# Graph network layers with adjacency products and cosine attention, split fp16 matmuls

A Trainium2 kernel in raw Bass, and a series of changes to it. Each change is traced through the code, then its result is given.

The kernel runs six passes over a 4096 x 4096 adjacency; each pass takes eight row groups of 512 rows in eight chunks. In every pass but attention the sync queue loads chunks into a four-slot `ring`, the scalar engine writes the fp16 high part to `ahi`, the vector engine writes the remainder to `alo`, and the tensor engine multiplies them with the features, which `mov` holds as a high and a low half, summing in `acc`. Stages for the previous row group (evacuation, normalisation and the weight product in `small`) are placed between chunks by the `PLACES` and `ATT_PLACES` tables, and the sync queue issues the DMA transposes into `hT` between its loads. Pass 2 is attention on cosine similarities. Semaphore counts computed by `at`, `chunk_no` and `exp_no` order all engines and DMA queues.

## The inputs

The reference program's inputs, by name, type and shape:

~~~text
x: float32 [4096, 256]
adj: float32 [4096, 4096]
L0_gnn_W: float32 [256, 256]
L1_gnn_weight: float32 [256, 256]
L1_gnn_bias: float32 [256]
L2_gnn_W: float32 [256, 256]
L2_gnn_b: float32 [256]
L3_gnn_W1: float32 [512, 256]
L3_gnn_W2: float32 [512, 256]
~~~

## The kernel

This version passes the check below. Parts that the changes do not touch are left out, as marked.

~~~python
from contextlib import ExitStack
import concourse.bass as bass
import numpy as np
from concourse import mybir
N = 4096
F = 256
P = 128
NB = N // P
GB = 4
NG = NB // GB
NC = NB // GB
GR = GB * P
FB = F // P
LO = F + 8
MW = 2 * LO
LN_EPS = 1e-5
ADJ_EPS = 1e-8
NORM_EPS = 1e-8
TINY = 1.2e-38
ADJ_SCALE = 256.0
W_SCALE = 64.0
P_SCALE = 4096.0
GN_SCALE = 64.0
OWN = 5
WARM = [60, 60]
LEAD = 3
HALF = GB // 2
NH = NB // HALF
NUMS = 3
PRE = -1
ATT = 2
TURNED = 4
def build(nc, x, adj_t, w0, wg, bias_g, w2, bias_2, w3a, w3b, sent, out):
    f32, f16 = mybir.dt.float32, mybir.dt.float16
    ALU, ACT = mybir.AluOpType, mybir.ActivationFunctionType
    ctx = ExitStack()
    with ctx:
        def sb(name, shape, dt):
            return ctx.enter_context(nc.sbuf_tensor(name, shape, dt))
        def pb(name, shape, dt):
            return ctx.enter_context(nc.psum_tensor(name, shape, dt))
        def sem(name):
            return ctx.enter_context(nc.semaphore(name))
# ... lines 44 to 57 left out
        adj = sb("adj", [P, 2, GB, GR], f32)
        ahi = sb("ahi", [P, 2, GB, GR], f16)
        alo = sb("alo", [P, 2, GB, GR], f16)
        expo = sb("expo", [P, 4, HALF * GR], f32)
        nums = sb("nums", [P, NUMS, GR], f32)
        ring = [adj[:, i, :, :].rearrange("p b n -> p (b n)") for i in range(2)]\
            + [expo[:, 2 * i:2 * i + 2, :].rearrange("p b n -> p (b n)") for i in range(2)]
        ev = sb("ev", [P, GB, F + 1], f32)
        o = sb("o", [P, GB, F], f32)
        oT = o[:, :, :].rearrange("p b n -> p (b n)").rearrange("p (f n) -> p f n", f=FB)
        squares = o[:, :, :].rearrange("p b n -> p (b n)").bitcast(f16).rearrange("p (b n) -> p b n", b=2 * GB)
        hsp = sb("hsp", [P, GB, 2, F], f16)
        o2 = nums[:, 0:2, :].rearrange("p b n -> p (b n)").rearrange("p (b n) -> p b n", b=GB)
        hsp2 = ev[:, :, :].rearrange("p b n -> p (b n)")[:, 0:GB * F].bitcast(f16)\
            .rearrange("p (b s n) -> p b s n", s=2, b=GB)
        own = sb("own", [P, GB, F], f32)
        hT = sb("hT", [P, GB * 2 * FB, P], f16)
        hTq = hT[:, :, :].rearrange("p (b q) n -> p q b n", q=2 * FB)
        bg = sb("bg", [P, F], f32)
        b2 = sb("b2", [P, F], f32)
        ident = sb("ident", [P, P], f16)
        ident32 = sb("ident32", [P, P], f32)
        diag = sb("diag", [P, NB], f32)
# ... lines 81 to 88 left out
        nmean = sb("nmean", [P, 2, GB], f32)
        shift = sb("shift", [P, 2, GB], f32)
        rowc = sb("rowc", [P, GB], f32)
        rowm = sb("rowm", [P, GB], f32)
        rowp = sb("rowp", [P, GB], f32)
        rden = sb("rden", [P, GB], f32)
        ssq = sb("ssq", [P, GB], f32)
        ssqc = sb("ssqc", [P, GB], f32)
        rnorm = sb("rnorm", [P, GB], f32)
        acc = pb("acc", [P, GB, GR], f32)
        psT = pb("psT", [P, 2, 2 * FB, P], f16)
        psW = pb("psW", [P, 2 * F], f32)
        psS = pb("psS", [P, 2, GR], f32)
        psT2 = psS[:, 0, :].bitcast(f16).rearrange("p (b q n) -> p b q n", b=2, q=2 * FB)
        psX = psT[:, :, :, :].rearrange("p b q n -> p (b q n)").bitcast(f32)
        w0_loaded = sem("w0_loaded")
        w_loaded = sem("w_loaded")
        b_loaded = sem("b_loaded")
        diag_loaded = sem("diag_loaded")
# ... lines 108 to 134 left out
        row_ready = sem("row_ready")
        rowp_ready = sem("rowp_ready")
        dinv_ready = sem("dinv_ready")
        den_ready = sem("den_ready")
        scaled = sem("scaled")
        preact = sem("preact")
        x_ready = sem("x_ready")
        stats_ready = sem("stats_ready")
        passed = sem("passed")
        turning = sem("turning")
        mv_ready = sem("mv_ready")
        var_ready = sem("var_ready")
        rstd_ready = sem("rstd_ready")
        shift_ready = sem("shift_ready")
        normed = sem("normed")
        h_hi = sem("h_hi")
        h_ready = sem("h_ready")
        h_turned = sem("h_turned")
        hT_kept = sem("hT_kept")
# ... lines 154 to 164 left out
        ALL = [0, 1, 2, 3, 4, 5]
        NORM = [PRE, 1, 2, 3]
        TURN = [1, 2, 3]
        SMALL = [PRE, 1, 2, 3, 4]
        SELF = [0, 1]
        RES = [1, 2, 3, 5]
        SCALED = [1, 2, 3]
        DIRECT = [3, 4]
        MOVE = [PRE, 0, 1, 2, 3, 4]
        def at(passes, p, g, per=1, k=1):
            return (g + NG * passes.index(p)) * per + k
        CROSS = [1, 3, 5]
        PLAIN = [0, 1, 3, 4, 5]
        def chunk_no(p, g, c):
            return (g + NG * PLAIN.index(p)) * NC + c
        def computed(g, j):
            return j >= GB * g
        def turned(g, j):
            return GB if j < GB * g else (j - GB * g if j < GB * (g + 1) else 0)
        def is_sent(g, H):
            return H >= NH // NC * (g + 1)
        def exp_no(g, j):
            return sum(NB - GB * h for h in range(g)) + j - GB * g + 1
        def sent_no(g, H):
            return sum(is_sent(a, b) and b % 4 == H % 4 and (a, b) <= (g, H) for a in range(NG) for b in range(NH))
# ... lines 190 to 192 left out
        def exp_slot_free(eng, g, H):
            g, H = (g, H - 4) if H >= 4 else (g - 1, H - 4 + NH)
            if g < 0:
                eng.wait_ge(split_ready, chunk_no(ATT - 1, NG - 1, NC - 2 + H % 4 // 2) + 1)
                return
            if computed(g, HALF * H):
# ... lines 199 to 203 left out
        def exp_of(j):
            return expo[:, j // HALF % 4, j % HALF * GR:(j % HALF + 1) * GR]
# ... lines 206 to 209 left out
        def small_bank(p, b):
            if p == TURNED:
                return (psW[:, :], psX, psS[:, 0, :], psS[:, 1, :])[b]
            if p == PRE:
                bank = (psW[:, :], psS[:, 1, :])[b // 2]
            elif p == 3:
                bank = psS[:, b // 2, :]
            else:
                bank = (psW[:, :], psX)[b // 2]
            return bank[:, (b % 2) * F:(b % 2 + 1) * F]
        block = ctx.enter_context(nc.Block())
        @block.sync
        def _(sp):
            def load_x(q):
                sp.dma_start(xres[:, GB * q:GB * (q + 1), :].rearrange("p b n -> p (b n)"),
                             x[q * P:(q + 1) * P, :]).then_inc(x_loaded[q], 16)
            def load(p, g, c, first=False):
                if not first:
                    q, h, e = (p, g, c - 4) if c >= 4 else ((p, g - 1, c + 4) if not isinstance(g, int) or g > 0
                                                            else (p - 1, NG - 1, c + 4))
                    if q == ATT:
                        sp.wait_ge(num_ready, h * NB + (GB * (c + 7) if c < 2 else GB * (c + 5)))
                    else:
                        sp.wait_ge(split_ready, chunk_no(q, h, e) + 1)
                row = g * (NC * P) + c * P
                sp.dma_start(ring[c % 4], adj_t[bass.ds(row, P), :]).then_inc(adj_loaded[c % 4], 16)
            def store(g):
                sp.wait_ge(x_ready, at(RES, 5, g))
                sp.dma_start(out[bass.ds(g * GR, GR), :].rearrange("(b p) n -> p b n", p=P),
                             xres[:, bass.ds(g * GB, GB), :]).then_inc(stored, 16)
            def load_others():
                for src, dst in zip([wg, w2, w3a, w3b], wraw[1:]):
                    sp.dma_start(dst, src).then_inc(w_loaded, 16)
                with nc.allow_non_contiguous_dma(reason="the diagonal's elements lie apart"):
                    row = GB * GR
                    for r in range(GB):
                        src = bass.AP(adj_t.tensor, r * (GR + P), [[row + 1, P], [(NC + 1) * P * row, NG]])
                        sp.dma_start(diag[:, :].rearrange("p (q r) -> p q r", r=GB)[:, :, r], src)\
                            .then_inc(diag_loaded, 16)
                sp.dma_start(bg[:, :], bias_g[0:1, :].to_broadcast([P, F])).then_inc(b_loaded, 16)
                sp.dma_start(b2[:, :], bias_2[0:1, :].to_broadcast([P, F])).then_inc(b_loaded, 16)
            def turn_h(p, g):
                sp.wait_ge(h_ready, at(SMALL, p, g))
                sp.wait_ge(small_ready, at(SMALL, p, g - 1, 2, 2))
                sp.sem_inc(turning, 1)
                sp.dma_start_transpose(hT[:, :, :], hsp[:, :, :, :].rearrange("p b s n -> p (b s n)"))\
                    .then_inc(hT_landed, 16)
            def turn_gn(g):
                sp.wait_ge(gn_ready, at([1], 1, g, GB, GB))
                sp.sem_inc(turning, 1)
                sp.dma_start_transpose(gnT[:, bass.ds(g * GB * 2 * FB, GB * 2 * FB), :],
                                       hsp[:, :, :, :].rearrange("p b s n -> p (b s n)")).then_inc(gnT_landed, 16)
            def group(p, g, first=False, turned_rows=None):
                for c in range(2 if first else 0, NC):
                    load(p, g, c, first=first and c < 4)
                    if turned_rows is not None and c == 0:
                        turn_h(*turned_rows)
                    if turned_rows is not None and turned_rows[0] == 1 and c == 3:
                        turn_gn(turned_rows[1])
                    if first and c == 3:
                        load_others()
                    if p == 5 and c == 5 and not isinstance(g, int):
                        store(g - 1)
            def send(g, H):
                sp.wait_ge(exp_ready, exp_no(g, HALF * H + HALF - 1))
                k = H % 2 * HALF
                rows = sent_rows(g, H // 2)
                to = sent[rows:rows + 2 * P, k * GR // 2:(k + HALF) * GR // 2]
                for e in range(2):
                    sp.dma_start(to[e * P:(e + 1) * P, :].rearrange("p (b n) -> p b n", b=HALF),
                                 expo[:, H % 4, :].rearrange("p (b n) -> p b n", b=HALF)[:, :, e * GR // 2:(e + 1) * GR // 2])\
                        .then_inc(exp_sent[H % 4], 16)
            def att_half(g, H):
                c = H // 2
                if g == 0 and H < 4:
                    sp.wait_ge(split_ready, chunk_no(ATT - 1, NG - 1, NC - 4 + c) + 1)
                else:
                    sp.wait_ge(num_ready, g * NB + HALF * (H - 3))
                row = (g * NC + c) * P
                cols = slice(H % 2 * HALF * GR, (H % 2 + 1) * HALF * GR)
                sp.dma_start(adj[:, c % 2, H % 2 * HALF:(H % 2 + 1) * HALF, :].rearrange("p b n -> p (b n)"),
                             adj_t[row:row + P, cols]).then_inc(half_loaded[H % 4], 16)
                if not computed(g, HALF * H):
                    exp_slot_free(sp, g, H)
                    for a in range(2):
                        sp.wait_ge(exp_sent[(2 * g + a) % 4], 32 * sent_no(c, 2 * g + a))
                    rows = sent_rows(c, g) + H % 2 * P
                    sp.dma_start(expo[:, H % 4, :], sent[rows:rows + P, :]).then_inc(exp_back[H % 4], 16)
# ... lines 298 to 304 left out
                load_x(q)
            for p in range(6):
                if p == ATT:
                    for g in range(NG):
                        for H in range(NH):
                            before = (g, H - 4) if H >= 4 else (g - 1, H - 4 + NH)
                            if before[0] >= 0 and is_sent(*before):
                                send(*before)
                            att_half(g, H)
                            if g == 0 and H == 1:
                                turn_h(1, NG - 2)
                            elif g == 0 and H == 3:
                                turn_gn(NG - 2)
                            elif g == 0 and H == 8:
                                turn_h(1, NG - 1)
                            elif g == 0 and H == 12:
                                turn_gn(NG - 1)
                            elif g > 0 and H == 11:
                                turn_h(ATT, g - 1)
                elif p in (1, 3):
                    group(p, 0)
                    group(p, 1, turned_rows=(ATT, NG - 1) if p == 3 else None)
                    with sp.Fori(2, NG) as g:
                        group(p, g, turned_rows=(p, g - 2))
                elif p == TURNED:
                    group(p, 0, turned_rows=(3, NG - 2))
                    group(p, 1, turned_rows=(3, NG - 1))
                    with sp.Fori(2, NG) as g:
                        group(p, g)
                else:
                    group(p, 0, first=p == 0)
                    with sp.Fori(1, NG) as g:
                        group(p, g)
            for b in range(GB):
                sp.wait_ge(x_ready, at(RES, 5, NG - 1, 1, b + 1))
                row = (NG - 1) * GR + b * P
                sp.dma_start(out[row:row + P, :], xres[:, (NG - 1) * GB + b, :]).then_inc(stored, 16)
            sp.wait_ge(stored, 16 * (NG - 1 + GB))
        @block.gpsimd
        def _(pool):
            nc.gpsimd.memset(ident[:, :], 0.0).then_inc(ident_zero, 1)
            nc.gpsimd.memset(neghalf[:, :], -0.5).then_inc(const_ready, 1)
            nc.gpsimd.memset(ident32[:, :], 0.0).then_inc(ident_zero, 1)
            pool.wait_ge(ident_zero, 2)
            nc.gpsimd.affine_select(out=ident32[:, :], in_=ident32[:, :], compare_op=ALU.not_equal, fill=1.0,
                                    base=0, pattern=[[-1, P]], channel_multiplier=1).then_inc(const_ready, 1)
            nc.gpsimd.affine_select(out=ident[:, :], in_=ident[:, :], compare_op=ALU.not_equal, fill=1.0,
                                    base=0, pattern=[[-1, P]], channel_multiplier=1).then_inc(const_ready, 1)
            pool.wait_ge(const_ready, 3)
            def rstd_of(p, g, u=0):
                pool.wait_ge(var_ready, at(NORM, p, g, 2, 2))
                nc.gpsimd.tensor_tensor(out=rstd[:, u, :], in0=vare[:, u, :], in1=neghalf[:, 0:GB], op=ALU.pow)\
                    .then_inc(rstd_ready, 1)
                pool.wait_ge(rstd_ready, at(NORM, p, g))
                nc.gpsimd.tensor_tensor(out=shift[:, u, :], in0=nmean[:, u, :], in1=rstd[:, u, :], op=ALU.mult)\
                    .then_inc(shift_ready, 1)
            def tail(p, g):
                if p in SELF:
                    pool.wait_ge(mov_ready, at(MOVE, p - 1, g, GB, GB))
                    if not (isinstance(g, int) and p == 0):
                        pool.wait_ge(sum_ready, at(SELF, p, g, 1, 0))
                    pool.wait_ge(split_ready, chunk_no(p, g, OWN) + 1)
                    rows = mov[p % 2][:, bass.ds(g * GB, GB), :]
                    nc.gpsimd.tensor_tensor(out=own[:, :, :], in0=rows[:, :, 0:F], in1=rows[:, :, LO:LO + F], op=ALU.add)\
                        .then_inc(own_ready, 1)
                if p == 0:
                    pool.wait_ge(row_ready, at([0], p, g, 2, 2))
                    nc.gpsimd.tensor_tensor(out=rowp[:, :], in0=rowc[:, :], in1=neghalf[:, 0:GB], op=ALU.pow)\
                        .then_inc(rowp_ready, 1)
                if p in NORM:
                    rstd_of(p, g)
                if p == 1:
                    for r in range(2):
                        pool.wait_ge(ssqc_ready, at([1], p, g, 2, r + 1))
                        nc.gpsimd.tensor_tensor(out=rnorm[:, 2 * r:2 * r + 2], in0=ssqc[:, 2 * r:2 * r + 2],
                                                in1=neghalf[:, 0:2], op=ALU.pow).then_inc(rnorm_ready, 1)
            with pool.Fori(0, NG, 2) as g:
                rstd_of(PRE, g, 0)
                rstd_of(PRE, g + 1, 1)
            pool.wait_ge(diag_one, 1)
            nc.gpsimd.tensor_tensor(out=d[:, :], in0=diag[:, :], in1=neghalf[:, :], op=ALU.pow).then_inc(d_ready, 1)
            for p in [0, 1, 2, 3]:
                if p == 0:
                    tail(0, 0)
                    with pool.Fori(1, NG) as g:
                        tail(p, g)
                else:
                    with pool.Fori(0, NG) as g:
                        tail(p, g)
        @block.tensor
        def _(pe):
            def product(p, g, c, b, k, first, last):
                jb = GB * c + k
                m = mov[p % 2]
                cols = slice(b * P, (b + 1) * P)
                hi, lo = ahi[:, c % 2, k, cols], alo[:, c % 2, k, cols]
                if p in CROSS:
                    both = m[:, jb, :].rearrange("p (s n) -> p s n", s=2)[:, :, 0:F]
                    nc.tensor.matmul(acc[:, b, :].rearrange("p (s n) -> p s n", s=2), hi, both, start=first, stop=False)
                    return nc.tensor.matmul(acc[:, b, 0:F], lo, m[:, jb, 0:F], start=False, stop=last)
                n = F + 2
                nc.tensor.matmul(acc[:, b, 0:n], hi, m[:, jb, 0:n], start=first, stop=False)
                nc.tensor.matmul(acc[:, b, 0:F], hi, m[:, jb, LO:LO + F], start=False, stop=False)
                return nc.tensor.matmul(acc[:, b, 0:n], lo, m[:, jb, 0:n], start=False, stop=last)
            def product_turned(g, c, f, k, first, last):
                m = mov[TURNED % 2][:, GB * c + k, :]
                hi, lo = m[:, f * P:(f + 1) * P], m[:, LO + f * P:LO + (f + 1) * P]
                nc.tensor.matmul(acc[:, f, :], hi, ahi[:, c % 2, k, :], start=first, stop=False)
                nc.tensor.matmul(acc[:, f, :], hi, alo[:, c % 2, k, :], start=False, stop=False)
                return nc.tensor.matmul(acc[:, f, :], lo, ahi[:, c % 2, k, :], start=False, stop=last)
            def turned_group(g, tp, tg):
                for c in range(NC):
                    pe.wait_ge(split_ready, chunk_no(TURNED, g, c) + 1)
                    moving_there(TURNED, g, c)
                    for b in range(GB):
                        f = b // (GB // FB)
                        half = range(b % (GB // FB) * FB, b % (GB // FB) * FB + FB)
                        if c == 0 and half[0] == 0:
                            if isinstance(g, int) and g == 0:
                                pe.wait_ge(ev_ready, at(ALL, TURNED - 1, NG - 1, GB, f + 1))
                            else:
                                pe.wait_ge(ev_ready, at(ALL, TURNED, g - 1, GB, GB // FB * (f + 1)))
                        for k in half:
                            last = product_turned(g, c, f, k, c == 0 and k == 0, c == NC - 1 and k == GB - 1)
# ... lines 429 to 434 left out
            def bank_free(p, g, b):
                if isinstance(g, int) and g == 0:
                    if p == TURNED + 1:
                        pe.wait_ge(ev_ready, at(ALL, TURNED, NG - 1, GB, min(GB // FB * (b + 1), GB)))
                    elif p > 0:
                        pe.wait_ge(ev_ready, at(ALL, p - 1, NG - 1, GB, b + 1))
                else:
                    pe.wait_ge(ev_ready, at(ALL, p, g - 1, GB, b + 1))
            def turn(g, r):
                pe.wait_ge(h_ready, at(SMALL, PRE, g))
                if g > 0:
                    pe.wait_ge(hT_kept, 2 * (g - 1) + r + 1)
# ... lines 447 to 453 left out
            def small(p, g, r):
                whi, wlo = weights_of[p]
                if p == TURNED:
                    pe.wait_ge(h_ready, at(SMALL, p, g))
                elif p == PRE:
                    pe.wait_ge(hT_kept, 2 * g + r + 1)
                else:
                    pe.wait_ge(hT_landed, 16 * at(TURN, p, g))
                if not isinstance(g, int) or g > 0:
                    pe.wait_ge(mov_ready, at(MOVE, p, g - 1, GB, 2 * r + 2))
                    if p == 1:
                        pe.wait_ge(gn_ready, at([1], p, g - 1, GB, GB))
                elif p > PRE:
                    pe.wait_ge(mov_ready, at(MOVE, p - 1, NG - 1, GB, 4))
                    if p == 2:
                        pe.wait_ge(gn_ready, at([1], 1, NG - 1, GB, 4))
                if p == 3:
                    for h in range(FB):
# ... lines 472 to 479 left out
                for b in (2 * r, 2 * r + 1):
                    to = small_bank(p, b)
                    for f in range(FB):
# ... lines 483 to 485 left out
                        last = nc.tensor.matmul(to, lo, whi[:, f, :], start=False, stop=f == FB - 1)
                last.then_inc(small_ready, 1)
            def step(name, p, g):
                if name == "W0W1":
# ... lines 490 to 494 left out
                elif name == "W0":
                    small(p, g, 0)
                elif name == "W1":
                    small(p, g, 1)
            PLACES = {(5, 1): "W0W1"}
            START_PLACES = {(0, 0): [("W0", 1)], (0, 1): [("W1", 1)], (0, 2): [("T0T1", 2)], (0, 3): [("W0", 2)],
                            (1, 0): [("W1", 2), ("T0T1", 3)], (1, 1): [("W0", 3)], (1, 2): [("W1", 3)]}
            for q in range(4, NC):
                for i, name in enumerate(["T0T1", "W0", "W1"]):
                    START_PLACES[q - 2, i] = [(name, q)]
            ATT_PLACES = [{14: "W0W1"}, {23: "W0W1"}]
            def moving_there(p, g, c):
                if isinstance(g, int) and g == 0:
                    pe.wait_ge(mov_ready, at(MOVE, p - 1, c, GB, 4))
            def group(p, g, tp, tg):
                for c in range(NC):
                    pe.wait_ge(split_ready, chunk_no(p, g, c) + 1)
                    moving_there(p, g, c)
                    for b in range(GB):
                        if c == 0:
                            bank_free(p, g, b)
                        for k in range(GB):
                            last = product(p, g, c, b, k, c == 0 and k == 0, c == NC - 1 and k == GB - 1)
                        if c == NC - 1:
                            last.then_inc(acc_ready, 1)
                        elif b == GB - 1:
                            last.then_inc(chunk_done, 1)
                        if tp in SMALL and tp != PRE and (c, b) in PLACES:
                            step(PLACES[c, b], tp, tg)
                        if tp == PRE:
                            for name, q in START_PLACES.get((c, b), []):
                                step(name, PRE, q)
            def similarity(g, j):
# ... lines 528 to 544 left out
                H = j // HALF
# ... lines 546 to 551 left out
            def cosines(g, j):
                if g == 0 and j % GB == 0:
                    pe.wait_ge(gnT_landed, 16 * at([1], 1, j // GB))
                k = turned(g, j)
                rows = slice(g * GB + k, (g + 1) * GB)
# ... lines 557 to 612 left out
        def _(act):
            act.dma_start(xres[:, 0:GB, :].rearrange("p b n -> p (b n)"), x[0:P, :]).then_inc(x_loaded[0], 16)
            act.dma_start(wraw[0], w0).then_inc(w0_loaded, 16)
            def hi_of_weights(part, loaded, count):
                act.wait_ge(loaded, count)
                nc.scalar.activation(wsp[:, 0, part], shared[:, part], ACT.Copy, scale=W_SCALE).then_inc(w_hi, 1)
            def split(p, g, c):
                act.wait_ge(adj_loaded[c % 4], at(PLAIN, p, g, 16 * NC // 4, (c // 4 + 1) * 16))
                first = isinstance(g, int) and g == 0
                if c >= 2:
                    act.wait_ge(chunk_done, at(PLAIN, p, g, NC - 1, c - 1))
                elif not (first and p == 0):
                    if c == 1:
                        act.wait_ge(acc_ready, at(ALL, p, g, GB, 0))
                    elif first and p == ATT + 1:
                        act.wait_ge(block_done, (NB - 1) * (NG - 1) + NB - GB)
                    else:
                        act.wait_ge(chunk_done, at(PLAIN, p, g, NC - 1, 0))
                nc.scalar.activation(ahi[:, c % 2, :, :].rearrange("p b n -> p (b n)"), ring[c % 4], ACT.Copy,
                                     scale=ADJ_SCALE)\
                    .then_inc(split_hi, 1)
# ... lines 634 to 639 left out
            def o_used(p, g):
# ... lines 641 to 644 left out
                else:
                    act.wait_ge(h_ready, at(SMALL, p, g))
            def evacuate(p, g):
                if p == TURNED:
# ... lines 649 to 656 left out
                for b in range(GB):
# ... lines 658 to 661 left out
                    else:
                        nc.scalar.activation(ev[:, b, :], acc[:, b, 0:F + 1], ACT.Copy,
                                             scale=1.0 if p == ATT else 1.0 / ADJ_SCALE).then_inc(ev_ready, 1)
            def blocks(g, b, n=1):
                return bass.ds(g * GB + b, n)
            def hi_of_t(p, g):
                act.wait_ge(sum_ready, at(SELF, p, g))
                act.wait_ge(d_ready, 1)
                for b in range(GB):
                    nc.scalar.activation(mov[1][:, blocks(g, b), 0:F], o[:, b, :], ACT.Copy, scale=d[:, blocks(g, b)])\
                        .then_inc(mov_hi, 1)
            def hi_of_h(p, g):
                o, hsp, u = work(p, g)
                if p == TURNED:
                    act.wait_ge(ev_ready, at(ALL, p, g, GB, GB))
                    q, e = (p - 1, NG - 1) if isinstance(g, int) and g == 0 else (p, g - 1)
                    act.wait_ge(small_ready, at(SMALL, q, e, 2, 2))
                    for f in range(FB):
                        nc.scalar.activation(hTq[:, f, :, :], oT[:, f, :].rearrange("p (b n) -> p b n", n=P), ACT.Relu)\
                            .then_inc(h_hi, GB // FB)
                    return
                act.wait_ge(shift_ready, at(NORM, p, g))
                if p == PRE:
                    if g >= 2:
                        act.wait_ge(h_turned, 2 * (g - 2) + 2)
                elif not isinstance(g, int) or g > 0:
                    if p == 1:
                        act.wait_ge(gnT_landed, 16 * at([1], p, g - 1))
                    else:
                        act.wait_ge(hT_landed, 16 * at(TURN, p, g - 1))
                elif p == 1:
                    act.wait_ge(h_turned, 2 * NG)
                elif p == 2:
                    act.wait_ge(gnT_landed, 16 * NG)
                else:
                    act.wait_ge(hT_landed, 16 * at(TURN, p - 1, NG - 1))
                for b in range(GB):
                    nc.scalar.activation(hsp[:, b, 0, :], xres[:, blocks(g, b), :].rearrange("p a n -> p (a n)"),
                                         ACT.Relu, bias=shift[:, u, b:b + 1], scale=rstd[:, u, b:b + 1])\
                        .then_inc(h_hi, 1)
            def keep_hT(g, r):
                act.wait_ge(h_turned, 2 * g + r + 1)
                if g > 0:
                    act.wait_ge(small_ready, 2 * (g - 1) + r + 1)
                nc.scalar.activation(hT[:, 2 * r * 2 * FB:2 * (r + 1) * 2 * FB, :],
                                     (psT2 if r == 1 else psT)[:, :, :, :].rearrange("p b q n -> p (b q) n"), ACT.Copy)\
                    .then_inc(hT_kept, 1)
            def small_out(p, b):
                return small_bank(p, b)[:, -F:]
            def hi_of_small(p, g, r):
                act.wait_ge(small_ready, at(SMALL, p, g, 2, r + 1))
                if p == 3:
                    nc.scalar.activation(directT[:, bass.ds(g * FB, FB), 2 * P * r:2 * P * (r + 1)],
                                         (psW[:, :], psX)[r].rearrange("p (f n) -> p f n", f=FB), ACT.Copy,
                                         scale=1.0 / W_SCALE)\
                        .then_inc(direct_ready, 2)
                for b in (2 * r, 2 * r + 1):
                    if p == TURNED:
                        nc.scalar.activation(direct[:, blocks(g, b), :], small_bank(p, b)[:, 0:F], ACT.Copy, scale=1.0 / W_SCALE)\
                            .then_inc(direct_ready, 1)
                    if p == 1:
                        nc.scalar.activation(squares[:, b, :], small_out(p, b), ACT.Square, scale=1.0 / W_SCALE,
                                             accum_out=ssq[:, b:b + 1]).then_inc(ssq_ready, 1)
                    nc.scalar.activation(mov[(p + 1) % 2][:, blocks(g, b), 0:F], small_out(p, b), ACT.Copy,
                                         scale=dinv_w[:, blocks(g, b)] if p == 2 else 1.0 / W_SCALE)\
                        .then_inc(mov_hi, 1)
            def hi_of_gn(p, g, r):
                act.wait_ge(rnorm_ready, at([1], p, g, 2, r + 1))
                act.wait_ge(mov_ready, at(MOVE, p, g, GB, 2 * r + 2))
                act.wait_ge(hT_landed, 16 * at(TURN, p, g))
                for b in (2 * r, 2 * r + 1):
                    nc.scalar.activation(hsp[:, b, 0, :], small_out(p, b), ACT.Copy, scale=rnorm[:, b:b + 1])\
                        .then_inc(gn_hi, 1)
            def stage(name, p, g):
                if name == "ev":
                    evacuate(p, g)
                elif name == "h":
                    if p == 0:
                        hi_of_t(p, g)
                    elif p in SMALL:
                        hi_of_h(p, g)
                elif p in SMALL and name in ("W0", "W1"):
                    hi_of_small(p, g, int(name[1]))
                elif p == 1 and name in ("n0", "n1"):
                    hi_of_gn(p, g, int(name[1]))
            PLACES = {0: ["ev"], 4: ["h"], 6: ["W0", "W1"], 7: ["n0", "n1"]}
            ATT_PLACES = [{2: ["ev"], 10: ["h"], 15: ["W0"], 16: ["W1"], 18: ["n0"], 19: ["n1"]},
                          {2: ["ev"], 17: ["h"], 26: ["W0"], 27: ["W1"]}]
            def group(p, g, tp, tg):
                for c in range(NC):
                    split(p, g, c)
                    for name in PLACES.get(c, []):
                        stage(name, tp, tg)
            def exponential(g, j):
                H = j // HALF
                if j % HALF == 0:
                    exp_slot_free(act, g, H)
                act.wait_ge(sim_ready, g * NB + j + 1)
                first = turned(g, j) * P
                nc.scalar.activation(exp_of(j)[:, first:], psS[:, j % 2, first:], ACT.Exp,
                                     scale=1.0 / (GN_SCALE * GN_SCALE)).then_inc(exp_ready, 1)
            def hi_of_numerators(g, j):
                n = g * NB + j
# ... lines 765 to 769 left out
                elif n >= 2 * GB:
                    if (n - 2 * GB) % NB == NB - 1:
                        act.wait_ge(acc_ready, at(ALL, ATT, g, GB, 0))
                    else:
                        before = n - 2 * GB
# ... lines 775 to 800 left out
            for p in range(6):
                if p == ATT:
                    act.wait_ge(dinv_ready, 2 * NG)
                    for g in range(NG):
                        att_group(g, *((ATT, g - 1) if g else (1, NG - 1)))
                    hi_of_numerators(NG - 1, NB - 1)
                else:
                    if p > 0:
                        group(p, 0, p - 1, NG - 1)
                    with act.Fori(1, NG) as g:
                        group(p, g, p, g - 1)
            stage("ev", 5, NG - 1)
        @block.vector
        def _(dve):
            for i in range(2):
                nc.vector.memset(mov[i][:, :, F:LO], 1.0).then_inc(ones_ready, 1)
            def blocks(g, b, n=1):
                return bass.ds(g * GB + b, n)
            def split(p, g, c):
                dve.wait_ge(split_hi, chunk_no(p, g, c) + 1)
                nc.vector.scalar_tensor_tensor(alo[:, c % 2, :, :].rearrange("p b n -> p (b n)"),
                                               ring[c % 4], ADJ_SCALE,
                                               ahi[:, c % 2, :, :].rearrange("p b n -> p (b n)"),
                                               ALU.mult, ALU.subtract).then_inc(split_ready, 1)
# ... lines 825 to 828 left out
            def add_direct(g):
                before = (TURNED - 1, NG - 1) if isinstance(g, int) and g == 0 else (TURNED, g - 1)
                dve.wait_ge(h_ready, at(SMALL, *before))
                dve.wait_ge(direct_ready, at(DIRECT, TURNED - 1, g, GB, GB))
                for f in range(FB):
                    dve.wait_ge(acc_ready, at(ALL, TURNED, g, GB, GB // FB * (f + 1)))
                    nc.vector.scalar_tensor_tensor(oT[:, f, :], acc[:, f, :], 1.0 / ADJ_SCALE,
                                                   directT[:, bass.ds(g * FB + f, 1), :].rearrange("p a n -> p (a n)"),
                                                   ALU.mult, ALU.add).then_inc(ev_ready, GB // FB)
            def epilogue(p, g):
# ... lines 839 to 841 left out
                if p in SELF:
# ... lines 843 to 845 left out
                    if p == 0:
                        nc.vector.tensor_scalar(rowm[:, :], ev[:, :, F], 0.0, None, ALU.is_gt)\
                            .then_inc(row_ready, 1)
                        nc.vector.tensor_scalar(rowc[:, :], ev[:, :, F], TINY, None, ALU.max).then_inc(row_ready, 1)
                    dve.wait_ge(sum_ready, at(SELF, p, g))
                if p == 0:
# ... lines 852 to 856 left out
                elif p == 2:
                    nc.vector.reciprocal(rden[:, :], ev[:, :, F]).then_inc(den_ready, 1)
                    dve.wait_ge(den_ready, at([2], p, g))
                    for b in range(GB):
# ... lines 861 to 880 left out
            def norm_stats(p, g):
# ... lines 882 to 892 left out
                for b in range(GB):
                    nc.vector.bn_aggr(mv[:, u, b, :], stats[:, b, :]).then_inc(mv_ready, 1)
                dve.wait_ge(mv_ready, at(NORM, p, g, GB, GB))
                nc.vector.tensor_scalar(nmean[:, u, :], mv[:, u, :, 0], -1.0, None, ALU.mult).then_inc(var_ready, 1)
                nc.vector.tensor_scalar(vare[:, u, :], mv[:, u, :, 1], LN_EPS, None, ALU.add).then_inc(var_ready, 1)
            def normalise(p, g):
                o, _, u = work(p, g)
# ... lines 900 to 904 left out
            def lo_of_h(p, g):
                o, hsp, _ = work(p, g)
                if p in NORM:
                    dve.wait_ge(normed, at(NORM, p, g, GB, GB))
                dve.wait_ge(h_hi, at(SMALL, p, g, GB, GB))
                if p == TURNED:
                    for f in range(FB):
                        last = nc.vector.scalar_tensor_tensor(hTq[:, FB + f, :, :],
                                                              oT[:, f, :].rearrange("p (b n) -> p b n", n=P), 0.0,
                                                              hTq[:, f, :, :], ALU.max, ALU.subtract)
                    last.then_inc(h_ready, 1)
                    return
                nc.vector.scalar_tensor_tensor(hsp[:, :, 1, :], o[:, :, :], 0.0, hsp[:, :, 0, :],
                                               ALU.max, ALU.subtract).then_inc(h_ready, 1)
            def lo_of_t(p, g):
                for b in range(GB):
# ... lines 921 to 927 left out
                nc.vector.scalar_tensor_tensor(dinv_w[:, blocks(g, 0, GB)], rowp[:, :], 1.0 / W_SCALE, rowm[:, :],
                                               ALU.mult, ALU.mult).then_inc(dinv_ready, 1)
            def small_out(p, b):
                return small_bank(p, b)[:, -F:]
            def lo_of_small(p, g, r):
                for b in (2 * r, 2 * r + 1):
                    dve.wait_ge(mov_hi, at(MOVE, p, g, GB, b + 1 if p == TURNED else 2 * r + 2))
                    m = mov[(p + 1) % 2]
                    nc.vector.scalar_tensor_tensor(m[:, blocks(g, b), LO:LO + F], small_out(p, b),
# ... lines 937 to 943 left out
            def lo_of_gn(p, g, r):
                for b in (2 * r, 2 * r + 1):
                    dve.wait_ge(gn_hi, at([1], p, g, GB, 2 * r + 2))
                    nc.vector.scalar_tensor_tensor(hsp[:, b, 1, :], small_out(p, b), rnorm[:, b:b + 1],
                                                   hsp[:, b, 0, :], ALU.mult, ALU.subtract).then_inc(gn_ready, 1)
            def stage(name, p, g):
                if name == "ev" and p in CROSS:
                    for b in range(GB):
                        add_cross(p, g, b)
                elif name == "ev" and p == TURNED:
                    add_direct(g)
                elif name == "epi":
                    epilogue(p, g)
                elif name == "x" and p in RES:
                    residual(p, g)
                elif name == "norm" and p in NORM:
                    normalise(p, g)
                elif name == "stats" and p in NORM:
                    norm_stats(p, g)
                elif name == "h":
                    if p == 0:
                        lo_of_t(p, g)
                    elif p in SMALL:
                        lo_of_h(p, g)
                elif p in SMALL and name == "W0":
                    if p == 1:
                        guard_norm(p, g, 0)
                    lo_of_small(p, g, 0)
                elif p in SMALL and name == "W1":
                    if p == 1:
                        guard_norm(p, g, 1)
                    lo_of_small(p, g, 1)
                elif p == 1 and name in ("n0", "n1"):
                    lo_of_gn(p, g, int(name[1]))
            PLACES = {0: ["ev"], 1: ["epi"], 2: ["x", "stats"], 3: ["norm"], 4: ["h"], 6: ["W0", "W1"], 7: ["n0", "n1"]}
            ATT_PLACES = [{2: ["ev"], 4: ["epi"], 6: ["x"], 7: ["stats"], 9: ["norm"], 10: ["h"], 15: ["W0"], 16: ["W1"],
                           18: ["n0"], 19: ["n1"]},
                          {4: ["epi"], 8: ["x"], 11: ["stats"], 14: ["norm"], 17: ["h"], 26: ["W0"], 27: ["W1"]}]
            def group(p, g, tp, tg):
                for c in range(NC):
                    split(p, g, c)
                    for name in PLACES.get(c, []):
                        stage(name, tp, tg)
            def numerators(g, j):
                n, H = g * NB + j, j // HALF
                if j % HALF == 0:
                    dve.wait_ge(half_loaded[H % 4], 16 * (g * NH // 4 + H // 4 + 1))
# ... lines 991 to 1043 left out
            dve.wait_ge(diag_loaded, 16 * GB)
            nc.vector.tensor_scalar(diag[:, :], diag[:, :], 1.0, None, ALU.add).then_inc(diag_one, 1)
            dve.wait_ge(b_loaded, 32)
            for p in range(6):
# ... lines 1048 to 1066 left out
def kernel(x, adj, L0_gnn_W, L1_gnn_weight, L1_gnn_bias, L2_gnn_W, L2_gnn_b, L3_gnn_W1, L3_gnn_W2):
    import concourse.bacc as bacc
    from concourse.bass_utils import run_bass_kernel_spmd
    def rows_on_partitions(w):
        return w.reshape(-1, P, w.shape[1]).transpose(1, 0, 2)
    def halves(w):
        return rows_on_partitions(np.concatenate([w[:F], w[F:]], axis=1))
# ... lines 1074 to 1086 left out
    for name, a in arrays.items():
        arrays[name] = np.ascontiguousarray(a)
        aps[name] = nc.dram_tensor(f"in_{name}", a.shape, mybir.dt.from_np(a.dtype), kind="ExternalInput").ap()
    out = nc.dram_tensor("out", (N, F), mybir.dt.float32, kind="ExternalOutput").ap()
    sent = nc.dram_tensor("sent", (NC * (NC - 1) * P, 2 * GR), mybir.dt.float32, kind="Internal").ap()
# ... lines 1092 to 1095 left out
~~~

## The check

Each version is built for the chip and then run in the instruction-level simulator with its race detector on. The run must end, and the outputs must be finite and agree with the reference within bounds. A version can fail by a data race (a PSUM bank conflict among them), a semaphore race, a deadlock, NaN or inf, wrong values, a read of memory that it has not written, or a refusal by the build. The simulator fills memory that was never written with NaN and refuses most reads of bytes that still belong to an earlier tile.

## Change 1, to the kernel above

~~~diff
--- before.py
+++ after.py
@@ -402,7 +402,7 @@
                     both = m[:, jb, :].rearrange("p (s n) -> p s n", s=2)[:, :, 0:F]
                     nc.tensor.matmul(acc[:, b, :].rearrange("p (s n) -> p s n", s=2), hi, both, start=first, stop=False)
                     return nc.tensor.matmul(acc[:, b, 0:F], lo, m[:, jb, 0:F], start=False, stop=last)
-                n = F + 2
+                n = LO
                 nc.tensor.matmul(acc[:, b, 0:n], hi, m[:, jb, 0:n], start=first, stop=False)
                 nc.tensor.matmul(acc[:, b, 0:F], hi, m[:, jb, LO:LO + F], start=False, stop=False)
                 return nc.tensor.matmul(acc[:, b, 0:n], lo, m[:, jb, 0:n], start=False, stop=last)
@@ -706,6 +706,18 @@
                 nc.scalar.activation(hT[:, 2 * r * 2 * FB:2 * (r + 1) * 2 * FB, :],
                                      (psT2 if r == 1 else psT)[:, :, :, :].rearrange("p b q n -> p (b q) n"), ACT.Copy)\
                     .then_inc(hT_kept, 1)
+            def turn_h(p, g):
+                act.wait_ge(h_ready, at(SMALL, p, g))
+                if not isinstance(g, int) or g > 0:
+                    act.wait_ge(small_ready, at(SMALL, p, g - 1, 2, 2))
+                else:
+                    act.wait_ge(small_ready, at(SMALL, SMALL[SMALL.index(p) - 1], NG - 1, 2, 2))
+                act.dma_start_transpose(hT[:, :, :], hsp[:, :, :, :].rearrange("p b s n -> p (b s n)"))\
+                    .then_inc(hT_landed, 16)
+            def turn_gn(g):
+                act.wait_ge(gn_ready, at([1], 1, g, GB, GB))
+                act.dma_start_transpose(gnT[:, bass.ds(g * GB * 2 * FB, GB * 2 * FB), :],
+                                        hsp[:, :, :, :].rearrange("p b s n -> p (b s n)")).then_inc(gnT_landed, 16)
             def small_out(p, b):
                 return small_bank(p, b)[:, -F:]
             def hi_of_small(p, g, r):
~~~

The change widens two of the matmuls that `product` issues for passes outside `CROSS` from `F + 2` to `LO` columns, and defines `turn_h` and `turn_gn` on the scalar queue without calling them. Two things are to be checked: whether columns `F` to `LO` of `mov` are all written before those matmuls read them, and whether the wider output stays within the part of `acc` that the passes leave free for it.

`nc.vector.memset(mov[i][:, :, F:LO], 1.0).then_inc(ones_ready, 1)` runs for both `mov` buffers and fills columns 256 to 263 of every row block. The old width read two of those columns and the new width reads all eight. One instruction writes them, and its increment fires on completion, so any ordering that covered columns 256 and 257 covers the other six.

`acc` is `[P, GB, GR]` in fp32, so `acc[:, b, :]` is 512 x 4 = 2048 bytes, which is one PSUM bank. An output of 264 columns stays in that bank. The Trainium skill's page on PSUM states that a group's first matmul clears the bits of the whole bank, so columns 258 to 263 start fresh and sum finite products with 1.0. The evacuation reads `acc[:, b, 0:F + 1]`, which ends before them. Pass 1 is in `CROSS`: after `bank_free` its first matmul overwrites all 512 columns.

The added `turn_h` and `turn_gn` are Python definitions; uncalled, they put nothing on the scalar queue.

Verdict: it passes the check.

Result: the version passed the check.

## Change 2, on top of change 1

~~~diff
--- before.py
+++ after.py
@@ -11,7 +11,7 @@
 NC = NB // GB
 GR = GB * P
 FB = F // P
-LO = F + 8
+LO = F + 2
 MW = 2 * LO
 LN_EPS = 1e-5
 ADJ_EPS = 1e-8
@@ -65,7 +65,6 @@
         ev = sb("ev", [P, GB, F + 1], f32)
         o = sb("o", [P, GB, F], f32)
         oT = o[:, :, :].rearrange("p b n -> p (b n)").rearrange("p (f n) -> p f n", f=FB)
-        squares = o[:, :, :].rearrange("p b n -> p (b n)").bitcast(f16).rearrange("p (b n) -> p b n", b=2 * GB)
         hsp = sb("hsp", [P, GB, 2, F], f16)
         o2 = nums[:, 0:2, :].rearrange("p b n -> p (b n)").rearrange("p (b n) -> p b n", b=GB)
         hsp2 = ev[:, :, :].rearrange("p b n -> p (b n)")[:, 0:GB * F].bitcast(f16)\
@@ -95,6 +94,7 @@
         ssq = sb("ssq", [P, GB], f32)
         ssqc = sb("ssqc", [P, GB], f32)
         rnorm = sb("rnorm", [P, GB], f32)
+        junk = sb("junk", [P, GB, F], f16)
         acc = pb("acc", [P, GB, GR], f32)
         psT = pb("psT", [P, 2, 2 * FB, P], f16)
         psW = pb("psW", [P, 2 * F], f32)
@@ -141,7 +141,6 @@
         x_ready = sem("x_ready")
         stats_ready = sem("stats_ready")
         passed = sem("passed")
-        turning = sem("turning")
         mv_ready = sem("mv_ready")
         var_ready = sem("var_ready")
         rstd_ready = sem("rstd_ready")
@@ -248,24 +247,9 @@
                             .then_inc(diag_loaded, 16)
                 sp.dma_start(bg[:, :], bias_g[0:1, :].to_broadcast([P, F])).then_inc(b_loaded, 16)
                 sp.dma_start(b2[:, :], bias_2[0:1, :].to_broadcast([P, F])).then_inc(b_loaded, 16)
-            def turn_h(p, g):
-                sp.wait_ge(h_ready, at(SMALL, p, g))
-                sp.wait_ge(small_ready, at(SMALL, p, g - 1, 2, 2))
-                sp.sem_inc(turning, 1)
-                sp.dma_start_transpose(hT[:, :, :], hsp[:, :, :, :].rearrange("p b s n -> p (b s n)"))\
-                    .then_inc(hT_landed, 16)
-            def turn_gn(g):
-                sp.wait_ge(gn_ready, at([1], 1, g, GB, GB))
-                sp.sem_inc(turning, 1)
-                sp.dma_start_transpose(gnT[:, bass.ds(g * GB * 2 * FB, GB * 2 * FB), :],
-                                       hsp[:, :, :, :].rearrange("p b s n -> p (b s n)")).then_inc(gnT_landed, 16)
-            def group(p, g, first=False, turned_rows=None):
+            def group(p, g, first=False):
                 for c in range(2 if first else 0, NC):
                     load(p, g, c, first=first and c < 4)
-                    if turned_rows is not None and c == 0:
-                        turn_h(*turned_rows)
-                    if turned_rows is not None and turned_rows[0] == 1 and c == 3:
-                        turn_gn(turned_rows[1])
                     if first and c == 3:
                         load_others()
                     if p == 5 and c == 5 and not isinstance(g, int):
@@ -311,26 +295,6 @@
                             if before[0] >= 0 and is_sent(*before):
                                 send(*before)
                             att_half(g, H)
-                            if g == 0 and H == 1:
-                                turn_h(1, NG - 2)
-                            elif g == 0 and H == 3:
-                                turn_gn(NG - 2)
-                            elif g == 0 and H == 8:
-                                turn_h(1, NG - 1)
-                            elif g == 0 and H == 12:
-                                turn_gn(NG - 1)
-                            elif g > 0 and H == 11:
-                                turn_h(ATT, g - 1)
-                elif p in (1, 3):
-                    group(p, 0)
-                    group(p, 1, turned_rows=(ATT, NG - 1) if p == 3 else None)
-                    with sp.Fori(2, NG) as g:
-                        group(p, g, turned_rows=(p, g - 2))
-                elif p == TURNED:
-                    group(p, 0, turned_rows=(3, NG - 2))
-                    group(p, 1, turned_rows=(3, NG - 1))
-                    with sp.Fori(2, NG) as g:
-                        group(p, g)
                 else:
                     group(p, 0, first=p == 0)
                     with sp.Fori(1, NG) as g:
@@ -732,7 +696,7 @@
                         nc.scalar.activation(direct[:, blocks(g, b), :], small_bank(p, b)[:, 0:F], ACT.Copy, scale=1.0 / W_SCALE)\
                             .then_inc(direct_ready, 1)
                     if p == 1:
-                        nc.scalar.activation(squares[:, b, :], small_out(p, b), ACT.Square, scale=1.0 / W_SCALE,
+                        nc.scalar.activation(junk[:, b, :], small_out(p, b), ACT.Square, scale=1.0 / W_SCALE,
                                              accum_out=ssq[:, b:b + 1]).then_inc(ssq_ready, 1)
                     nc.scalar.activation(mov[(p + 1) % 2][:, blocks(g, b), 0:F], small_out(p, b), ACT.Copy,
                                          scale=dinv_w[:, blocks(g, b)] if p == 2 else 1.0 / W_SCALE)\
@@ -752,13 +716,18 @@
                         hi_of_t(p, g)
                     elif p in SMALL:
                         hi_of_h(p, g)
+                elif name == "T":
+                    if p in TURN:
+                        turn_h(p, g)
                 elif p in SMALL and name in ("W0", "W1"):
                     hi_of_small(p, g, int(name[1]))
                 elif p == 1 and name in ("n0", "n1"):
                     hi_of_gn(p, g, int(name[1]))
-            PLACES = {0: ["ev"], 4: ["h"], 6: ["W0", "W1"], 7: ["n0", "n1"]}
-            ATT_PLACES = [{2: ["ev"], 10: ["h"], 15: ["W0"], 16: ["W1"], 18: ["n0"], 19: ["n1"]},
-                          {2: ["ev"], 17: ["h"], 26: ["W0"], 27: ["W1"]}]
+                elif p == 1 and name == "G":
+                    turn_gn(g)
+            PLACES = {0: ["ev"], 4: ["h"], 5: ["T"], 6: ["W0", "W1"], 7: ["n0", "n1", "G"]}
+            ATT_PLACES = [{2: ["ev"], 10: ["h"], 11: ["T"], 15: ["W0"], 16: ["W1"], 18: ["n0"], 19: ["n1"], 21: ["G"]},
+                          {2: ["ev"], 17: ["h"], 18: ["T"], 26: ["W0"], 27: ["W1"]}]
             def group(p, g, tp, tg):
                 for c in range(NC):
                     split(p, g, c)
@@ -819,8 +788,12 @@
                 else:
                     if p > 0:
                         group(p, 0, p - 1, NG - 1)
-                    with act.Fori(1, NG) as g:
-                        group(p, g, p, g - 1)
+                    if p in TURN:
+                        for g in range(1, NG):
+                            group(p, g, p, g - 1)
+                    else:
+                        with act.Fori(1, NG) as g:
+                            group(p, g, p, g - 1)
             stage("ev", 5, NG - 1)
         @block.vector
         def _(dve):
~~~

The change moves the transposes from the sync queue to the scalar queue, unrolls its loops in passes 1 and 3, shrinks `LO`, replaces `squares` by `junk` and drops `turning`. Two things are to be checked: whether each transpose is issued once, after all that `turn_h` and `turn_gn` await can arrive, and whether the `mov` layout stays consistent for all readers at the new `LO`.

On the scalar queue `T` follows `h`. Pass 1 issues `turn_h(1, 0..6)`, `att_group` issues `turn_h(1, 7)` and `turn_h(2, 0..6)`, pass 3 issues `turn_h(2, 7)` and `turn_h(3, 0..6)`, and pass 4 issues `turn_h(3, 7)`. These 24 transposes bring `hT_landed` to 384, the last count in `small`: 16 * (7 + 16 + 1). `G` gives eight more, 128 on `gnT_landed`.

`h_ready` needs `normed`, from the vector engine's earlier `norm`, and `h_hi`, from the scalar engine's own `h`. The `small_ready` count was already awaited in the preceding row group's `hi_of_small`. `gn_ready` needs `gn_hi`, raised by `n0` and `n1` ahead of `G`. All transposes leave from one queue, so the Trainium skill's DMA rule against two transposing streams is kept.

With `LO` = 258, `MW` is 516. The memset fills columns 256 and 257; the low half lies at 258:514. `CROSS` splits the row into halves of 258 and reads 256 of each, `n = LO` reads 0:258, and `product_turned` and `own` start from `LO`. Every printed reader follows the same constant.

Verdict: it passes the check.

Result: the version passed the check.

## Change 3, on top of change 2

~~~diff
--- before.py
+++ after.py
@@ -788,12 +788,8 @@
                 else:
                     if p > 0:
                         group(p, 0, p - 1, NG - 1)
-                    if p in TURN:
-                        for g in range(1, NG):
-                            group(p, g, p, g - 1)
-                    else:
-                        with act.Fori(1, NG) as g:
-                            group(p, g, p, g - 1)
+                    with act.Fori(1, NG) as g:
+                        group(p, g, p, g - 1)
             stage("ev", 5, NG - 1)
         @block.vector
         def _(dve):
~~~

The change replaces the unrolled scalar-engine loops of passes 1 and 3 by `act.Fori`, so that the group number becomes a register. Two things are to be checked: whether the `small_ready` count in `turn_h` is right when the register form stands for row group 0, and whether the branch that `hi_of_h` then takes still protects `hsp` from being overwritten before its readers finish.

`act.Fori(1, NG)` makes the same seven trips, with row group `g - 1` now a register. For row group 0 `turn_h` takes its first branch, `at(SMALL, p, g - 1, 2, 2)`. In pass 1 that is (-1 + 8) * 2 + 2 = 16, and the integer branch gave (7 + 0) * 2 + 2 = 16. In pass 3 it is (-1 + 24) * 2 + 2 = 48, against (7 + 16) * 2 + 2 = 48. Both counts mean that the preceding row group's `small` has finished with `hT`.

In `hi_of_h` pass 3 waits for `hT_landed` at 16 * (-1 + 16 + 1) = 256, equal to `16 * at(TURN, 2, NG - 1)`. Pass 1 now waits for `gnT_landed` at 16 * (-1 + 1) = 0 in place of `h_turned` at 16.

The scalar engine has met that `h_turned` count already. `keep_hT(7, 1)` waits for 2 * 7 + 1 + 1 = 16 on this queue and then raises `hT_kept` to 16, which `small(PRE, 7, 1)` needs. Its `mov` rows feed pass 0 through `moving_there`. `split(1, 1, 4)`, just ahead of this `h`, needs 66 on `chunk_done`, past pass 0's 56. So PRE's transposes have read `hsp` before it is overwritten.

Verdict: it passes the check.

Result: the version passed the check.
